# A change to a kernel

A Trainium2 kernel in Tile. Each change is traced through the code before it is run; then its result is given, and at the end why.

## The kernel

This version passes the check below. Parts that the changes do not touch are left out, as marked.

~~~python
from contextlib import ExitStack
import math
import concourse.bass as bass
import concourse.tile as tile
from concourse import mybir
from concourse.masks import make_identity
from concourse._compat import with_exitstack
F32 = mybir.dt.float32
F32R = mybir.dt.float32r
I32 = mybir.dt.int32
BF16 = mybir.dt.bfloat16
AF = mybir.ActivationFunctionType
# ... lines 13 to 16 left out
class EdgePlan:
    def __init__(self, n_nodes, n_tiles, n_free, nb):
# ... lines 19 to 28 left out
        self.inner = [b for b in range(nb) if b not in self.dense]
        self.order = [*self.dense, *self.inner]
        self.each = -(-n_nodes // nb)
        assert self.each < P
        self.first = [b * self.each for b in range(nb)]
        self.size = [min(self.each, n_nodes - n) for n in self.first]
        b0, b1 = self.inner[0], self.inner[-1]
# ... lines 36 to 41 left out
        for k in range(self.groups):
            unit = list(range(self.group0 + EG * k, self.group0 + EG * (k + 1)))
            lo, hi = self.row(window[unit[0]][0]), self.row(window[unit[-1]][1] - 1)
            bs = tuple(b for b in range(lo // P, hi // P + 1) if b in self.inner)
            if len(bs) == 1:
                limits = (bs[0] * P if bs[0] > b0 else 0, (bs[0] + 1) * P if bs[0] < b1 else nb * P)
            else:
                limits = (bs[0] * P + P // 2, bs[1] * P + P // 2)
                assert len(bs) == 2 and limits[0] <= lo and hi < limits[1]
# ... lines 51 to 54 left out
class Plan:
# ... lines 56 to 60 left out
    def op(self, engine, us, fn, after=(), take=(), give=(), lag=0.08, rank=None, order=False, level=None):
        o = Plan.Op()
        o.engine, o.us, o.fn, o.take, o.give, o.lag, o.rank, o.level = engine, us, fn, list(take), list(give), lag, rank, level
        if engine == "PE":
            o.lag = max(lag, Plan.BEHIND)
        o.after = [(a, a.us if order and a.engine == engine else a.us + (0.0 if a.engine == engine == "PE" else a.lag))
# ... lines 67 to 72 left out
    def emit(self):
        for o in reversed(self.ops):
            o.tail = o.us + o.lag + max((b.tail for b in o.nexts), default=0.0)
        order = self.times()
        for o in order:
            if o.fn:
                o.fn()
    def times(self):
        left, order, t = list(self.ops), [], 0.0
        free, buffers, back = {"POOL": 3.0}, dict(self.buffers), []
        ranks = {o: o.rank if o.rank else (4, -o.tail) for o in left}
        key = lambda o: (*(ranks[o] if o.level is None else (o.level, *ranks[o][1:])), o.n)
        while left:
# ... lines 86 to 89 left out
            for o in left:
                if free.get(o.engine, 0.0) > t + 1e-6 or any(buffers[k] < o.take.count(k) for k in o.take):
# ... lines 92 to 96 left out
            for o in can.values():
                if any(buffers[k] < o.take.count(k) for k in o.take):
                    continue
                o.at = t
                for k in o.take:
# ... lines 102 to 105 left out
                order.append(o)
# ... lines 107 to 111 left out
        return order
@with_exitstack
def gnn_layer(ctx, tc, x, edges, edge_groups, firsts, fourths, windows, w_self, w_rel, w_ffn1, w_ffn2, brel_in, rows_in, bf1_in, out, n_edges):
    nc = tc.nc
    N, D = out.shape
    R = w_rel.shape[0]
    F = w_ffn1.shape[1]
    NT = edges.shape[2]
    NB = -(-N // P)
# ... lines 121 to 124 left out
    ep = EdgePlan(N, NT, n_edges - N, NB)
    NG = ep.each
    NC = R * NB
    HOTS = 4
    OUTER = ep.dense
    inner = ep.inner
    B0 = inner[0]
    at_of = {b: n for n, b in enumerate(ep.order)}
    ND = len(OUTER)
    SL = windows.shape[1] // 4
    PE, DVE, ACT = mybir.EngineType.PE, mybir.EngineType.DVE, mybir.EngineType.Activation
    const = ctx.enter_context(tc.tile_pool(name="const", bufs=1))
# ... lines 137 to 165 left out
        nc.sync.dma_start(to, bass.AP(tensor=rows_in.tensor, offset=rows_in.offset + n0,
                                      ap=[[0, P], [1, n1 - n0]]))
# ... lines 168 to 201 left out
    GROUP0, GROUPS = ep.group0, ep.groups
    INNER = len(inner)
# ... lines 204 to 226 left out
    def node_constants():
# ... lines 228 to 231 left out
        for b in range(NB):
            n = ep.size[b]
            nc.vector.tensor_scalar(node_f[:n, at_of[b]:at_of[b] + 1], place[:n], float(ep.first[b]), None, op0=ALU.add)
            if b in inner:
# ... lines 236 to 284 left out
    KEPT = 9
# ... lines 286 to 324 left out
    limits = ep.limits
# ... lines 326 to 357 left out
    before = early.tile([P, 4, NB], F32, name="before")
# ... lines 359 to 367 left out
    def rows_of(table_, at, to, b0=0, b1=NB):
# ... lines 369 to 466 left out
    def group_columns():
# ... lines 468 to 471 left out
        nc.vector.scalar_tensor_tensor(inside, d, float((inner[-1] + 1) * P), wgt_g, op0=ALU.is_lt, op1=ALU.mult)
# ... lines 473 to 477 left out
    QT = 4
    UNIT = SL // 4
# ... lines 480 to 486 left out
    def slot_hots(d, u):
        of = turned_fields[d][:, :, u * UNIT:(u + 1) * UNIT]
        nb_, np_ = UNIT // TB, UNIT // TP
# ... lines 490 to 502 left out
    def slot_sums(d, u, q, low, high, place):
        if (d, u, q) == (d, 0, 0):
            sums_w[OUTER[d]] = const.tile([P, NC, P], F32, tag="sums_w", name=f"sums_w{d}", bufs=2)
# ... lines 506 to 508 left out
        for i in range(QT):
            t = q * QT + i
# ... lines 511 to 513 left out
    def empty_sums(d, u, q, p):
        n0 = 2 * (u * UNIT + q * QT)
        nc.vector.tensor_reduce(
            sums_w[OUTER[d]][:NG + 1, :, n0:n0 + 2 * QT].rearrange("p c (t h) -> p t h c", h=2),
            p[:NG + 1, :QT * 3 * 2 * NC].rearrange("p (t a h c) -> p t h c a", t=QT, a=3, h=2),
# ... lines 519 to 534 left out
    def first_norm(zi, name, got, pool_pow=False):
# ... lines 536 to 540 left out
        def centred():
            got["a"] = edge.tile([P, D], F32, tag="ow", name=f"za_{name}", bufs=OW)
            nc.vector.scalar_tensor_tensor(got["a"], zi, got["mean"], g1_bc, op0=ALU.subtract, op1=ALU.mult)
        def scaled():
            got["x1"] = edge.tile([P, D], F32, tag="ow", name=f"x1_{name}", bufs=OW)
            nc.vector.scalar_tensor_tensor(got["x1"], got["a"], got["t"][:, 1:2], b1_bc, op0=ALU.mult, op1=ALU.add)
        def bias():
# ... lines 548 to 550 left out
        return [("st", "DVE", 0.68, stats_, []), ("mean", "DVE", 0.36, mean_, ["st"])] + rs + [
            ("a", "DVE", 0.70, centred, ["mean"]), ("x1", "DVE", 0.72, scaled, ["a", "r3"]),
            ("bias", "DVE", 0.66, bias, ["x1"])]
# ... lines 554 to 562 left out
    def feed_forward(x1T_b, box, members, name, halves=False):
        cuts = (0, 3 * D // 4, D)
        nn = members[-1][0].stop
        pus = {}
        def up(f):
            pu = pus[f] = ps.tile([P, D], F32, tag="ps", name=f"pu_{name}_{f}")
            for k in range(KD):
                nc.tensor.matmul(pu[:, :nn], w1_sb[:, k, f * P:(f + 1) * P], x1T_b()[:, k, :nn],
                                 start=(k == 0), stop=(k == KD - 1))
        def act(f):
            nc.scalar.activation(box["gT"][:, f, :nn], pus[f][:, :nn], AF.Gelu, bias=bf1[:, f:f + 1])
        def down(i):
            at, zi, xi, store = members[i]
            n = at.stop - at.start
            cols = [slice(*c) for c in zip(cuts, cuts[1:])] if halves else [slice(0, D)]
            po, got = {}, {}
            def part(h, f0, f1):
                c = cols[h]
                w = c.stop - c.start
                if f0 == 0:
                    po[h] = ps.tile([P, D], F32, tag="ps", name=f"po_{name}_{i}_{h}")
                for f in range(f0, f1):
                    nc.tensor.matmul(po[h][:n, :w], box["gT"][:, f, at], w2_sb[:, f, c],
                                     start=(f == 0), stop=(f == KF - 1))
            def summed(h):
                c = cols[h]
                if h == 0:
                    got["y"] = edge.tile([P, D], F32, tag="ow", name=f"y_{name}_{i}", bufs=OW)
                    got["st"] = work.tile([P, 2, 6], F32, tag="bn", name=f"st_y{name}_{i}", bufs=HOTS)
                nc.vector.tensor_add(got["y"][:n, c], po[h][:n, :c.stop - c.start], zi[:n, c])
            def stats_(h):
                nc.vector.bn_stats(got["st"][:n, h, :], got["y"][:n, cols[h]])
            def mean_():
                got["mean"], got["t"] = aggregate(got["st"][:n, :len(cols), :], f"y{name}_{i}")
            def centred():
                got["a"] = edge.tile([P, D], F32, tag="ow", name=f"ya_{name}_{i}", bufs=OW)
                nc.vector.scalar_tensor_tensor(got["a"][:n], got["y"][:n], got["mean"], g2_bc[:n],
                                               op0=ALU.subtract, op1=ALU.mult)
            def scaled():
                for c in (slice(0, 5 * D // 8), slice(5 * D // 8, D)) if halves else cols:
                    nc.vector.scalar_tensor_tensor(got["y"][:n, c], got["a"][:n, c], got["t"][:, 1:2], xi[:n, c],
                                                   op0=ALU.mult, op1=ALU.add)
                    store(got["y"], c)
            n_f = 4 if halves else 2
            parts = [(h, f, f + n_f, n_f * 0.87 * (cols[h].stop - cols[h].start) / D, lambda h=h, f=f: part(h, f, f + n_f))
                     for h in range(len(cols)) for f in range(0, KF, n_f)]
            norm = []
            for h in range(len(cols)):
                w = (cols[h].stop - cols[h].start) / D
                norm.append((f"y{h}", "DVE", 0.66 * w, lambda h=h: summed(h),
                             [f"po{h}", "z"] + ([f"y{h - 1}"] if h else [])))
                norm.append((f"st{h}", "DVE", 0.70 * w, lambda h=h: stats_(h), [f"y{h}"]))
            norm.append(("mean", "DVE", 0.36, mean_, [f"st{h}" for h in range(len(cols))]))
            norm += [] if halves else rsqrt_steps(got, "mean")
            norm.append(("a", "DVE", 0.70, centred, ["mean"]))
            norm += root_steps(got, "mean") if halves else []
            norm.append(("scaled", "DVE", 0.72, scaled, ["a", "r3", "x"]))
            norm.append(("stored", "SP", 0.0, None, ["scaled"]))
            return parts, norm
        return [(lambda f=f: up(f), lambda f=f: act(f)) for f in range(KF)], [down(i) for i in range(len(members))]
    def store_block(b, o, c):
        n, at = ep.size[b], ep.first[b]
        whole = n if n == P else n // 16 * 16
        nc.sync.dma_start(out[at:at + whole, c], o[:whole, c])
        if whole < n:
            nc.scalar.dma_start(out[at + whole:at + n, c], o[whole:n, c])
    MS = 8
    WARM = 8
    ES = 6
    LAND = 3.0
    OHS = 3
    OW = 5
    GT = 2
    GATHER = 1.3
    SLACK = 1.2
    PAUSE = 200
    RUN = 4
    LATER = 0.3
    PARTED = 1, 2
    LA = 3
# ... lines 643 to 650 stand in the diff
        stats = x_stats(0)
        def next_norm(i):
            nonlocal stats
            if i < NB:
                pre_norm(i, stats)
            if i + 1 < NB:
                stats = x_stats(i + 1)
        warm = ps_one.tile([P, D], F32, tag="one", name="warm")
        for _ in range(WARM):
            nc.tensor.matmul(warm, zeros[:, :P], zeros, start=True, stop=True)
        next_norm(0)
        for k, n in ((0, 1), (1, 1), (2, 2)):
            transposed(hT[0][:, k:k + n, :], z[:, 0, k * P:(k + n) * P], f"h0_{k}")
        next_norm(1)
        hots, waiting, later, sums_now = {}, units[:EARLY], [], []
        for r in range(R):
            for i in range(NB):
                def next_transposed():
                    transposed(hT[i + 1], z[:, i + 1, :], f"h{i + 1}")
                    next_norm(i + 2 if i == 0 else i + 3)
                table_rows(r, i, next_transposed if r == 0 and i + 1 < NB else None)
                for d, u, q in sums_now:
                    p = slot_sums(d, u, q, *hots[d, u], ((ps_one, "one"), (ps_acc, "acc"), (ps_add, "add"), (ps_add, "add"))[q % 4])
                    empty_sums(d, u, q, p)
                sums_now = [later.pop(0) for _ in range(min(PER_ROW, len(later)))]
                if r == 0 and i < 3:
                    if i == 0:
                        next_norm(3)
                        find_tiles()
                    rows_of_tiles(2 * i, min(2 * i + 2, NB))
                if (r, i) == (0, 3):
                    find_windows()
                if (r, i) == (1, 0):
                    edge_columns()
                if (r, i) == (1, 1):
                    slot_weights(0, ND)
                    slot_fields()
                if (r, i) == (1, 4):
                    slot_weights(ND, NB)
                    slot_degrees()
# ... lines 691 to 697 stand in the diff
                    hots[d, u] = slot_hots(d, u)
                    later += [(d, u, q) for q in range(UNIT // QT)]
                if (r, i) == (1, NB - 1):
                    group_columns()
                if r == 3 and i < KD:
                    nc.vector.tensor_add(ws_sb[:, i, i * P:(i + 1) * P], ws_sb[:, i, i * P:(i + 1) * P], ident)
                if (r, i) == (3, 0):
                    for g_bc in (g1_bc, g2_bc):
                        nc.vector.tensor_scalar(g_bc, g_bc, 1.0 / RS, None, op0=ALU.mult)
                if (r, i) == FIRST_AT:
                    first_edges()
                    load_first_edges()
                if (r, i) == (2, NB - 1):
                    set_limits(0)
# ... lines 712 to 717 stand in the diff
        for d in range(ND):
            if d not in turned_fields:
                turn_fields(d)
# ... lines 721 to 727 stand in the diff
    at_ = {}
    first_ready = op("DVE", 2.4, first_columns, rank=(0.3,), level=6)
    def read_outside():
        at_["outside"] = nc.values_load(n_out[0:1, 0:1], min_val=0, max_val=8 * P * NT)
    own = {}
    for n, b in enumerate(ep.order):
        first, second, added = self_part(b)
        rank = (2, 0.1 * n) if n < len(OUTER) else (5, n)
        s = op("PE", 1.735, first, take=["ps"], rank=rank)
        s = op("PE", 1.735, second, after=[s], give=["T"], lag=0.25, rank=rank)
        own[b] = op("DVE", 0.68, added, after=[s], give=["ps"], rank=(0.6,) if b in OUTER else None)
    shifted = {}
    for n, b in enumerate(ep.order):
        shifted[b] = op("DVE", 0.69, lambda b=b: nc.vector.tensor_add(xs[:, b, :], xs[:, b, :], b2_bc),
                        after=[own[b]], rank=(0.9, n), level=7)
    acc = {}
    adds = {b: [] for b in range(NB)}
    def pause():
        for _ in range(2):
            nc.gpsimd.memset(zeros[:, :PAUSE], 0.0)
    def gather(j, ms):
        ms[j] = edge.tile([P, D], F32, tag="ms", name=f"ms_{j}", bufs=MS)
        nc.gpsimd.indirect_dma_start(
            out=ms[j], out_offset=None, in_=table[:, :],
            in_offset=bass.IndirectOffsetOnAxis(ap=row_i[:, j:j + 1], axis=0))
    def first_row(j, ms, box):
        box["sum"] = ps_add.tile([P, D], F32, tag="add", name=f"ea_{j}")
        nc.scalar.activation(box["sum"], ms[j], AF.Copy, scale=wgt[:, j:j + 1])
    def high(j, box):
        box["high"] = edge.tile([P, D], F32R, tag="es", name=f"eh_{j}", bufs=ES)
        nc.scalar.copy(box["high"], box["sum"])
    def low(j, box):
        box["low"] = edge.tile([P, D], F32R, tag="es", name=f"el_{j}", bufs=ES)
        nc.vector.tensor_sub(box["low"], box["sum"], box["high"].bitcast(F32))
    def parted(k, units):
        return k % PARTED[1] < PARTED[0] and k + 3 < len(units)
    def row_added(j, ms, box, parts):
        k, q = divmod(j - GROUP0, EG)
        to = box["sum"]
        if q == EG - 1 and not parts:
            to = edge.tile([P, D], F32, tag="es", name=f"es_{j}", bufs=ES)
        nc.vector.scalar_tensor_tensor(to, ms[j], wgt_g[:, k, q - 1:q], box["sum"], op0=ALU.mult, op1=ALU.add)
        box["sum"] = to
    def edge_hots(bs, units, ohs):
        ng, j = len(units), units[0][0]
        ohs[0] = edge.tile([P, G, P], F32R, tag="oh", name=f"oh_{j}", bufs=OHS)
        d, row = (dst_f, node_row[:, bs[0] * P:(bs[0] + 1) * P]) if len(bs) == 1 else (dst_mod, node_row[:, :P])
        d = d[:, j:j + EG * ng].rearrange("p (k q) -> p k q", q=EG)[:, :, 0]
        nc.vector.tensor_tensor(
            ohs[0][:, :ng, :], d.unsqueeze(2).to_broadcast([P, ng, P]),
            row.unsqueeze(1).to_broadcast([P, ng, P]), op=ALU.is_equal)
    def edge_sum(bs, k, q, last, ohs, box):
        first = k == 0
        if first:
            acc[bs] = ps_acc.tile([P, D], F32, tag="acc", name=f"acc{bs[0]}_{len(bs)}")
            if len(bs) == 1:
                nc.tensor.matmul(acc[bs], deg_T[:, bs[0] - B0, :], brel, start=True, stop=False)
                first = False
        if "low" in box:
            nc.tensor.matmul(acc[bs], ohs[0][:, q, :], box["high"], start=first, stop=False)
            nc.tensor.matmul(acc[bs], ohs[0][:, q, :], box["low"], start=False, stop=last)
        else:
            nc.tensor.matmul(acc[bs], ohs[0][:, q, :].bitcast(F32), box["sum"], start=first, stop=last)
    def add_first(b, q, ms):
        nc.vector.scalar_tensor_tensor(z[:, b, :], ms[-b, q], x_on[:, b - B0, q:q + 1], z[:, b, :], op0=ALU.mult, op1=ALU.add)
    def gather_first(b, q, ms):
        ms[-b, q] = edge.tile([P, D], F32, tag="ms", name=f"ms_first{b}_{q}", bufs=MS)
        nc.gpsimd.indirect_dma_start(
            out=ms[-b, q], out_offset=None, in_=table[:, :],
            in_offset=bass.IndirectOffsetOnAxis(ap=x_row[:, b - B0, q:q + 1], axis=0))
    def add_to(b, of, rows_):
        nc.vector.scalar_tensor_tensor(z[rows_, b, :], of()[rows_, :], rdeg[rows_, at_of[b]:at_of[b] + 1], z[rows_, b, :],
                                       op0=ALU.mult, op1=ALU.add)
    H = P // 2
    ms = {}
    g_last, g_before, n = None, None, 0
    for bs, units_ in of_sum.items():
        m, k0 = None, 0
        for b in inner:
            if bs == ((b, b + 1) if b < inner[-1] else (b,)):
                for q in range(EG - 1):
                    g_last = op("POOL", GATHER, lambda b=b, q=q: gather_first(b, q, ms), after=[g_last, first_ready],
                                take=["ms"], lag=LAND, order=True, rank=(0, n))
                    adds[b].append(op("DVE", 0.75, lambda b=b, q=q: add_first(b, q, ms), after=[g_last, own[b]],
                                      give=["ms"], lag=SLACK, rank=(0.3, n)))
        for k, unit in enumerate(units_):
            box, needs, got = {}, [], []
            rank = (0, n)
            if k % G == 0:
                k0 = k
                some = units_[k:k + G]
                ohs = [None]
                hots_op = op("DVE", 0.17 * len(some) + 0.03, lambda bs=bs, some=some, ohs=ohs: edge_hots(bs, some, ohs),
                             after=[g_before], take=["oh"], rank=(0.5, n), level=0.01)
            for j in unit:
                if n and n % RUN == 0:
                    g_last = op("POOL", 0.5, pause, after=[g_last], order=True, rank=rank)
                g_before = g_last
                g_last = op("POOL", GATHER, lambda j=j: gather(j, ms), after=[g_last], take=["ms"], lag=LAND, order=True,
                            rank=rank)
                got.append(g_last)
                n += 1
            h = None
            for q, (j, g) in enumerate(zip(unit, got)):
                whole = q == len(unit) - 1
                if q == 0:
                    h = op("ACT", 0.69, lambda j=j, box=box: first_row(j, ms, box), after=[g],
                           take=["add"], give=["ms"], lag=SLACK, rank=rank)
                else:
                    parts = parted(k, units_)
                    h = op("DVE", 0.75, lambda j=j, box=box, parts=parts: row_added(j, ms, box, parts), after=[g, h],
                           take=["es"] if whole and not parts else [],
                           give=["ms"] + (["add"] if whole and not parts else []), lag=LATER, rank=rank, level=0.2)
                    if whole and parts:
                        h = op("ACT", 0.65, lambda j=j, box=box: high(j, box), after=[h], take=["es"], rank=rank, level=6)
                        h = op("DVE", 0.7, lambda j=j, box=box: low(j, box), after=[h], take=["es"], give=["add"], rank=rank, level=0.1)
            end = unit is units_[-1]
            parts = parted(k, units_)
            m = op("PE", (0.47 if parts else 0.87) + (0.87 if k == 0 and len(bs) == 1 else 0.0), lambda bs=bs, k=k, q=k - k0, end=end, ohs=ohs, box=box: edge_sum(bs, k, q, end, ohs, box),
                   after=[h, hots_op, m], take=["acc"] if k == 0 else [],
                   give=["es"] * (1 + parts) + (["oh"] if unit is some[-1] else []), lag=0.25, rank=rank, level=0.6)
        for q, b in enumerate(bs):
            half_ = slice(0, P) if len(bs) == 1 else slice(H, P) if q == 0 else slice(0, H)
            m = op("DVE", 0.72, lambda b=b, bs=bs, half_=half_: add_to(b, lambda: acc[bs], half_),
                   after=[m, own[b]], give=["acc"] if b == bs[-1] else [], rank=(0.3, n), level=0.45)
            adds[b].append(m)
    def chunk_load(b, c, n):
        t = edge.tile([P, CH, D], F32, tag="tr", name=f"tr_{b}_{c}", bufs=LA)
        kept.update({(b, c + k): t[:, k, :] for k in range(n)})
        nc.sync.dma_start(t[:NG + 1, :n, :], table[c * P:(c + n) * P, :].rearrange("(k p) d -> p k d", p=P)[:NG + 1])
    def chunk_sum(b, c, first, last):
        if first:
            acc[b,] = ps_one.tile([P, D], F32, tag="one", name=f"acc{b}")
        nc.tensor.matmul(acc[b,], sums_w[b][:NG + 1, c, :], kept[(b, c) if (b, c) in kept else c][:NG + 1],
                         start=first, stop=last)
    m, ld, t, here = {b: None for b in OUTER}, None, None, {}
    summed, h, e = {}, None, None
    def weights_of(d):
        nonlocal h, e
        for i, (dd, u) in enumerate(units):
            if dd != d or i < EARLY:
                continue
# ... lines 870 to 882 stand in the diff
        weights_of(d)
        order = (*stay, *range(NC - KEPT)) if d != 1 else (*range(NC - KEPT), *stay)
        for c in order:
            if c not in stay and (b, c) not in here:
                n = min(CH, NC - KEPT - c)
                ld = op("SP", 0.3, lambda b=b, c=c, n=n: chunk_load(b, c, n), after=[ld], take=["tr"], lag=6.2, order=True,
                        rank=(0, i))
                here.update({(b, c + k): ld for k in range(n)})
            first, last = m[b] is None, c == order[-1]
# ... lines 892 to 898 stand in the diff
                op("PE", 0.1, read_outside, after=[t, m[b]], rank=(2, 2.165), level=0.45)
            i += 1
    for b in OUTER:
        adds[b].append(op("DVE", 0.72, lambda b=b: add_to(b, lambda: acc[b,], slice(0, P)),
                          after=[m[b], own[b]], give=["one"], rank=(0.4,)))
    turned = {}
    sums_done = {}
    x1T = {}
    def copy_turned(p, b):
        x1T[b] = const.tile([P, KD, P], F32, tag="T", name=f"x1T_{b}", bufs=NB)
        nc.scalar.copy(x1T[b], p[0])
    for b in range(NB):
        got, dep = {}, adds[b]
        steps = first_norm(z[:, b, :], b, got, pool_pow=(b == inner[-1]))
        made = {}
        for name, eng, us, fn, needs in steps:
# ... lines 915 to 921 stand in the diff
        turned[b] = op("ACT", 0.62, lambda p=p, b=b: copy_turned(p, b), after=[t], take=["T"], give=["ps"], rank=None)
        sums_done[b] = made["bias"]
    d_last = down_last = None
    turned_g2, root_of = [], const.tile([P, 1], F32, name="root_of")
    for blocks in together:
        members, n = [], 0
        last = blocks == together[-1]
        for b in blocks:
            nb_ = ep.size[b]
            members.append((slice(n, n + nb_), z[:, b, :], xs[:, b, :], lambda o, c, b=b: store_block(b, o, c)))
            n += nb_
        box = {}
        def new_gT(box=box, name=blocks[0]):
            box["gT"] = edge.tile([P, KF, P], F32, tag="gT", name=f"gT_{name}", bufs=GT)
        ups, downs = feed_forward(lambda b=blocks[0]: x1T[b], box, members, blocks[0], halves=last)
        gel = []
        for f, (up, act) in enumerate(ups):
            d_last = op("PE", 1.66 if len(blocks) > 1 else 0.89,
                        (lambda up=up, new_gT=new_gT: (new_gT(), up())) if f == 0 else up,
                        after=[turned[b] for b in blocks] + [d_last], take=["ps"] + (["gT"] * 2 if f == 0 else []),
                        give=["T"] if f == KF - 1 else [], rank=None, level=4.5)
            gel.append(op("ACT", 0.46 if len(blocks) > 1 else 0.37, act, after=[d_last], give=["ps"], rank=None))
        if last:
            turned_g2 = [op("DVE", 0.4, lambda: nc.vector.tensor_scalar(g2_bc, g2_bc, -RS / 2, None, op0=ALU.mult),
                            after=turned_g2),
                         op("ACT", 1.5, lambda: nc.scalar.activation(root_of, ones, AF.Sqrt), after=gel)]
        for i, (parts, norm) in enumerate(downs):
            made, d = {}, d_last
            behind = down_last
            for h, f0, f1, us, fn in parts:
                d = op("PE", us, fn, after=gel[f0:f1] + [d, behind], take=["ps"] if f0 == 0 else [],
                       give=["gT"] * (2 // len(downs)) if f1 == KF and h == parts[-1][0] else [], rank=None)
                made[f"po{h}"] = down_last = d
            made["z"] = sums_done[blocks[i]]
# ... lines 956 to 962 stand in the diff
    with tc.manual_schedule(engines={PE, DVE, ACT, mybir.EngineType.Pool, mybir.EngineType.SP}):
        todo.emit()
    with tc.If(at_["outside"] > 0):
        dg = const.tile([P, NB], F32, name="dg_all")
        nc.vector.memset(dg, 0.0)
        nc.vector.memset(z, 0.0)
        nc.vector.tensor_scalar(g2_bc, g2_bc, -2 / RS, None, op0=ALU.mult)
        with tc.For_i(0, NT, 1) as j:
            gi = const.tile([P, 1], I32, name="gi")
            nc.vector.tensor_copy(gi, row_i[:, bass.ds(j, 1)])
            gw = const.tile([P, 2], F32, name="gw")
            nc.vector.tensor_copy(gw[:, 0:1], ed[:, 1, bass.ds(j, 1)])
            gm = edge.tile([P, D], F32, tag="ow", name="gm", bufs=OW)
            nc.gpsimd.indirect_dma_start(
                out=gm, out_offset=None, in_=table[:, :],
                in_offset=bass.IndirectOffsetOnAxis(ap=gi[:, 0:1], axis=0))
            gt = const.tile([P, 1], I32, name="gt")
            nc.vector.tensor_scalar(gw[:, 1:2], typ_f[:, bass.ds(j, 1)], float(NP), float(NG), op0=ALU.mult, op1=ALU.add)
            nc.vector.tensor_copy(gt, gw[:, 1:2])
            gb = edge.tile([P, D], F32, tag="ow", name="gb", bufs=OW)
            nc.gpsimd.indirect_dma_start(
                out=gb, out_offset=None, in_=table[:, :],
                in_offset=bass.IndirectOffsetOnAxis(ap=gt[:, 0:1], axis=0))
            nc.vector.tensor_add(gm, gm, gb)
            nc.vector.tensor_copy(gw[:, 1:2], wgt[:, bass.ds(j, 1)])
            go = edge.tile([P, NP], F32, tag="gT", name="go", bufs=GT)
            nc.vector.tensor_scalar(go, node_row, gw[:, 0:1], gw[:, 1:2],
                                    op0=ALU.is_equal, op1=ALU.mult)
            pd = ps.tile([P, D], F32, tag="ps", name="pd")
            for b in range(NB):
                pg = ps_one.tile([P, D], F32, tag="one", name=f"pg{b}")
                nc.tensor.matmul(pg[:NG], go[:, b * NG:(b + 1) * NG], gm, start=True, stop=True)
                nc.vector.tensor_add(z[:NG, b, :], z[:NG, b, :], pg[:NG])
                nc.tensor.matmul(pd[:NG, b:b + 1], go[:, b * NG:(b + 1) * NG], ones, start=True, stop=True)
            nc.vector.tensor_add(dg[:NG], dg[:NG], pd[:NG, :NB])
        nc.vector.tensor_scalar(dg, dg, 1.0, None, op0=ALU.max)
        nc.vector.reciprocal(dg, dg)
        with tc.For_i(0, NB, 1) as b:
            xb = edge.tile([P, D], F32, tag="ms", name="xb", bufs=MS)
            nc.sync.dma_start(xb, x[bass.ds(b * NG, P), :])
            st = work.tile([P, 6], F32, tag="bn", name="st_again", bufs=HOTS)
            nc.vector.bn_stats(st, xb)
            mean, rt = aggregate(st, "x_again")
            rsqrt_pow(rt)
            zb = edge.tile([P, D], F32, tag="ms", name="zb", bufs=MS)
            nc.vector.tensor_scalar(zb, xb, mean, 0.0, op0=ALU.subtract, op1=ALU.max)
            nc.vector.tensor_add(xb, xb, b2_bc)
            hT_ = const.tile([P, KD, P], F32, tag="T", name="hT_again", bufs=NB)
            transposed(hT_, zb, "h_again")
            pz = ps.tile([P, D], F32, tag="ps", name="pz_again")
            for k in range(KD):
                nc.tensor.matmul(pz, hT_[:, k, :], ws_sb[:, k, :], start=(k == 0), stop=(k == KD - 1))
            nc.vector.scalar_tensor_tensor(zb, pz, rt[:, 1:2], bself_bc, op0=ALU.mult, op1=ALU.add)
            rd = work.tile([P, 1], F32, tag="rd", name="rd")
            nc.vector.tensor_copy(rd, dg[:, bass.ds(b, 1)])
            ext = edge.tile([P, D], F32, tag="ms", name="ext", bufs=MS)
            nc.vector.tensor_copy(ext, z[:, bass.ds(b, 1), :].rearrange("p b d -> p (b d)"))
            nc.vector.scalar_tensor_tensor(zb, ext, rd, zb, op0=ALU.mult, op1=ALU.add)
            got = {}
            for _, _, _, step, _ in first_norm(zb, "again", got):
                step()
            x1T_ = const.tile([P, KD, P], F32, tag="T", name="x1T_again", bufs=NB)
            transposed(x1T_, got["x1"], "x1_again")
            box = {"gT": edge.tile([P, KF, P], F32, tag="gT", name="gT_again", bufs=GT)}
            ups, downs = feed_forward(
                lambda: x1T_, box,
                [(slice(0, P), zb, xb, lambda o, c: nc.sync.dma_start(out[bass.ds(b * NG, NG), :], o[:NG]))], "again")
            for up, act in ups:
                up()
                act()
            for parts, norm in downs:
                for *_, step in parts:
                    step()
                for _, _, _, step, _ in norm:
                    if step:
                        step()
_WS = ["L0_gnn_W_self", "L0_gnn_W_rel", "L0_gnn_W_ffn1", "L0_gnn_W_ffn2"]
_ROWS = ["L0_gnn_b_self", "L0_gnn_ln1_g", "L0_gnn_ln1_b", "L0_gnn_ln2_g",
         "L0_gnn_ln2_b", "L0_gnn_b_ffn2"]
_OUTS = [((625, 512), "float32")]
def kernel(**inputs):
# ... lines 1044 to 1051 left out
    def tiled(v, fill):
        v = _np.concatenate([v, _np.full(nt * P - n_edges, fill, v.dtype)])
        v = v.reshape(nt, P).copy()
        at = slice(ep.group0, ep.group0 + EG * ep.groups)
        v[at] = v[at].reshape(ep.groups, P, EG).transpose(0, 2, 1).reshape(EG * ep.groups, P)
# ... lines 1057 to 1059 left out
    ep = EdgePlan(n_nodes, nt, n_edges - n_nodes, -(-n_nodes // P))
    fields = _np.stack([padded(a["src"], 0), padded(a["dst"], n_nodes - 1), padded(a["edge_type_4"], 0),
                        padded(a["edge_weight"], 0).view(_np.int32)], axis=1)
    fields = fields[ep.group0 * P:(ep.group0 + EG * ep.groups) * P].reshape(ep.groups * P, 4 * EG)
# ... lines 1064 to 1075 left out
    brel = _np.pad(a["L0_gnn_b_rel"], ((0, 0), (0, (P - ep.each - 1) * a["x"].shape[1])))
# ... lines 1077 to 1090 left out
~~~

## The check

Each version is built for the chip and then run in the instruction-level simulator with its race detector on. The run must end, and the outputs must be finite and agree with the reference within bounds. A version can fail by a data race, a semaphore race, a deadlock, NaN or inf, wrong values, a read of memory that it has not written, or a refusal by the build. The simulator fills memory that was never written with NaN and refuses most reads of bytes that still belong to an earlier tile. Tile gives a tile its slot at its first write; tiles of one tag take their slots in the order in which the code first writes them, while other ready work may be reordered; a deadlock over slots is found when the kernel is built.

## Change 1, to the kernel above

~~~diff
--- before.py
+++ after.py
@@ -643,8 +643,8 @@
     CH = 2
     FIRST_AT = (2, 3)
     units = [(d, u) for d in range(ND) for u in range(SL // UNIT)]
-    EARLY = 5
-    PER_ROW = 2
+    EARLY = 7
+    PER_ROW = 3
     with tc.manual_schedule(engines={PE, DVE, ACT, mybir.EngineType.Pool}):
         nc.scalar.activation(gelu_of, ones, AF.Gelu)
         node_constants()
@@ -691,7 +691,7 @@
                     degrees_turned = relation_degrees()
                 if (r, i) == (2, 2):
                     degrees_turned()
-                if (r, i) >= (1, 3) and waiting and len(later) + len(sums_now) <= PER_ROW:
+                if (r, i) >= (1, 3) and waiting and len(later) + len(sums_now) <= UNIT // QT:
                     d, u = waiting.pop(0)
                     if d not in turned_fields:
                         turn_fields(d)
@@ -712,6 +712,7 @@
                     set_limits(1)
                     total_outside = count_outside()
             later_loads(r)
+        assert not waiting
         for d, u, q in sums_now + later:
             p = slot_sums(d, u, q, *hots[d, u], ((ps_one, "one"), (ps_acc, "acc"), (ps_add, "add"), (ps_add, "add"))[q % 4])
             empty_sums(d, u, q, p)
@@ -721,7 +722,7 @@
     early_stack.close()
     edge = ctx.enter_context(tc.tile_pool(name="edge", bufs=3))
     of_sum = ep.of_sum
-    together = [[b] for b in ep.order]
+    together = [[b] for b in (*OUTER[:-1], *inner[:-1], OUTER[-1], inner[-1])]
     G = 4
     todo = Plan(dict(ms=MS, es=ES, oh=OHS, tr=LA, ps=4, acc=1, one=1, add=2, ow=2 * OW, gT=2 * GT, T=0, low=2))
     op = todo.op
@@ -870,13 +871,13 @@
             box = {}
             free = m[OUTER[d - 2]] if d >= 2 and u == 0 else None
             h = op("DVE", 2.9, lambda d=d, u=u, box=box: box.update(hots=slot_hots(d, u)), after=[h], take=["low"],
-                   rank=(0.55, i), level=0.4)
+                   rank=(0.55, i), level=0.18)
             for q in range(UNIT // QT):
                 mm = op("PE", 0.33, lambda d=d, u=u, q=q, box=box: box.update(p=slot_sums(d, u, q, *box["hots"], (ps, "ps"))),
                         after=[h, e, free], take=["ps"], give=["low"] if q == UNIT // QT - 1 else [], lag=0.25,
                         rank=(2, 1 + 0.01 * i), level=0.55)
                 e = op("DVE", 0.57, lambda d=d, u=u, q=q, box=box: empty_sums(d, u, q, box["p"]), after=[mm], give=["ps"],
-                       rank=(0.5, i), level=0.4)
+                       rank=(0.5, i), level=0.18)
             summed[d] = e
     stay, i = list(range(NC - KEPT, NC)), 0
     for d, b in enumerate(OUTER):
@@ -892,7 +893,7 @@
             m[b] = op("PE", 0.87, lambda b=b, c=c, first=first, last=last: chunk_sum(b, c, first, last),
                       after=[m[b], here.get((b, c)), summed.get(d)], take=["one"] if first else [],
                       give=["tr"] if (b, c) in here and (c % CH == CH - 1 or c == NC - KEPT - 1) else [], lag=0.25,
-                      rank=(2, 2 + 0.01 * i), level=4.5)
+                      rank=(2, 2 + 0.01 * i), level=4.4)
             if i == 8:
                 t = op("PE", 0.1, lambda: total_outside(), after=[m[b], first_ready], take=["ps"], give=["ps"], lag=2.0, rank=(2, 2.085))
             if i == 16:
@@ -915,7 +916,7 @@
             made[name] = op(eng, us, fn, after=[made[a] for a in needs] if needs else dep + [own[b]],
                             lag=1.0 if name == "x1" and b != inner[-1] else 0.08, take=["ow"] * (2 if name in ("a", "x1") else 0),
                             give=["ow"] * {"x1": 2, "bias": 1}.get(name, 0),
-                            rank=(0.4,) if b in OUTER and name != "bias" else None)
+                            rank=(0.4, b), level=None if name == "bias" else 0.05)
         p = [None]
         t = op("PE", 0.46, lambda got=got, p=p, b=b: p.__setitem__(0, turn(got["x1"], f"x1_{b}")),
                after=[made["x1"]], take=["ps"], give=["ow"], rank=(1,))
@@ -956,7 +957,7 @@
             made["x"] = shifted[blocks[i]]
             for name, eng, us, fn, needs in norm:
                 made[name] = op(eng, us, fn, after=[made[a] for a in needs] + (turned_g2 if last and name == "mean" else []),
-                                take=["ow"] * (2 if name in ("y0", "a") else 0),
+                                level=0.15 if name[0] == "y" else None, take=["ow"] * (2 if name in ("y0", "a") else 0),
                                 give=["ps"] if name[0] == "y" else ["ow"] * 4 if name == "stored" else [], rank=None)
             if not last:
                 turned_g2.append(made["a"])
~~~

### Trace

1. Hunks in order.
 - `EARLY = 7`, `PER_ROW = 3`: how many units get slot sums inside the table loop, and how many quarters per row. Touches the one-hots and tags "one", "acc", "add" and `sums_w`.
 - The admission test becomes `<= UNIT // QT`.
 - `assert not waiting` runs after the loops.
 - `together` takes the last OUTER block after `inner[:-1]`.
 - `slot_hots` and `empty_sums` in the Plan: level 0.4 to 0.18.
 - `chunk_sum`: level 4.5 to 4.4.
 - First-norm steps: `rank=(0.4, b)`, with level 0.05 unless the step is bias.
 - Feed-forward steps named y*: level 0.15.

2. Numbers. 625 nodes give NB = 5 and each = 125. The loop handles r == 3, and `edge_type_4` suggests R = 4, so NC = 20. `empty_sums` writes `n0 = 2 * (u * UNIT + q * QT)`, 8 columns each time. Filling 128 columns needs SL = 64, UNIT = 16 and UNIT // QT = 4. The product's width is 4*3*2*20 = 480 fp32, within a bank of 512. Four units per d. ND is left out; `d >= 2` and `sums_w` with bufs=2 suggest 3.

3. Run the table loop, units A to G. Each row emits `sums_now`, pops three from `later`, then admits if at most 4 are pending.
 - (1,3): 0 pending, admit A. 
 - (1,4): now A0-A2, later A3; 4 pending, admit B.
 - (2,0): emit A0-A2; now A3,B0,B1, later B2,B3; 5 pending, none admitted.
 - (2,1): emit A3,B0,B1; now B2,B3; 2 pending, admit C.
 - (2,2): emit B2,B3; now C0-C2, later C3; admit D.
 - (2,3): none. (2,4): admit E. (3,0): admit F. (3,1): none. (3,2): emit E3,F0,F1, admit G.
 Seven are admitted, so `waiting` is empty. The assert holds with two rows to spare.

4. Could three units of one-hots be live at once, when the Plan counts `low=2`? C is written at (2,1) after the emission of A3; only B is pending. D comes at (2,2) after B3. G comes at (3,2) after E3, with F2,F3 pending. Never more than two. Under the old constants B was admitted at (2,0) with A2,A3 pending, so an overlap of two units already had to fit. A write of C waits only for work issued earlier, hence no cycle.

5. PSUM for the early sums: quarters map by q % 4 to one, acc, add, add. In (2,1) the run A3,B0,B1 uses add, one, acc. Each `slot_sums` is followed at once by its `empty_sums`, so the next taker of "one" waits for a DVE read already issued. Could `relation_degrees()` at (1,4) hold one of these until `degrees_turned()` at (2,2)? Its body is left out. Old rows (2,0) and (2,1) emitted A0-A3 through one, acc and both add slots in that same interval, and the new rows ask for no other tag.

6. Inputs of the earlier work: B is now built at (1,4), after `slot_weights(ND, NB)` in that row; it is of d = 0, whose weights come at (1,1). E is the first unit of d = 1 and moves `turn_fields(1)` to (2,4), again after `slot_fields()` at (1,1) and `slot_weights(0, ND)`. The body of `turn_fields` is left out. No printed line between (2,4) and the old place (3,1) writes the fields by name.

7. Handover to the Plan. `i < EARLY` skips 0-6. Unit 7 is (1,3), then (2,0) to (2,3). `sums_w[OUTER[1]]` was created early at E, q = 0, so (1,3) adds into an existing tile. For d = 0 nothing is summed in the Plan: `summed.get(0)` is None, and its early sums are already issued. Leftover G quarters are emitted by `for d, u, q in sums_now + later`. At (3,3) G0-G2 are in `sums_now`, at (3,4) they are emitted and G3 moves over, and the tail loop emits G3. All 16+12 early quarters are written once.

8. Third `sums_w` tile: its slot is that of OUTER[0]. `free = m[OUTER[d - 2]]` sits in the `after` list of the unit-0 products, and the emptying follows those. The lower level 0.18 changes choice among ready ops only, not `after`. The slot's last reader, the final `chunk_sum` of OUTER[0], is issued first.

9. Keys. `key` builds `(level, *ranks[o][1:])` plus `o.n`. `(0.4, b)` gives (0.05, b, n), and rank None with level 0.15 gives (0.15, -tail, n). All entries are numbers, so comparisons are legal. The conditional `level=0.15 if name[0] == "y" else None` parses as a keyword before `take`.

10. New FFN order. The last element remains `[inner[-1]]`, so `last` still selects halves, the `g2_bc` scaling and the Sqrt preload. `turned_g2` collects `a` of the four others, whatever their order. Last's `mean` waits for it, and its `a` needs mean; `g2_bc` is therefore scaled after four reads and before the fifth. All blocks appear once: OUTER[:-1], inner[:-1], OUTER[-1], inner[-1]. "T" has NB = 5 slots, given by five `second` ops, so an x1T can be copied early without waiting for an FFN turn.

11. Does a longer wait for OUTER[-1] create a cycle? Its chunk sums use ps_one and have no FFN op in `after`. The FFN of inner blocks depends on `adds` of both edge sums and on own. The PE chain through `d_last` orders ups only. `chunk_sum` at 4.4 now precedes ready ups at 4.5, which only delays the latter.

12. Tag "ow", ten half-units. In first norm, `a` takes 2, `x1` takes 2 and gives 2, then bias and turn give 1 each. Could a half from one block and a half from another be counted as a whole free tile? Yes in principle: A's turn done and B's bias done count as 2 while both tiles are held. A DVE taker placed before A's bias could then wait on itself, if B's turn too stood behind that taker. It needs the other four tiles held at that moment. Bias now ranks 0.4 rather than 4, so it follows its x1 sooner, and the window narrows. The y ops at 0.15 take tiles sooner, yet each needs a finished FFN on PE, about 7 us of ups apiece, so y tiles do not bunch. Five y tiles without any `a` would need every block's FFN done while `a` starves; the last FFN starts after edge work has drained. This is not excluded by a line, but no printed timing leads to it.

13. Race check on z: `st` waits for `adds[b]` and `own[b]`, bias for x1, y0 for `sums_done`. `xs` is covered by `made["x"]`. Priority changes do not remove any of these edges. The stored tile is given back only after the `store` calls are issued, and Tile supplies the semaphore. PSUM "ps" is taken once per half and given by y0 and y1, so the count still balances.

14. Weighing. The schedule fits its assert, live one-hots stay at two, and the sums are complete and singly written. The riskiest new access is C's one-hot write at (2,1) over A's slot, closed by the emission of `sums_now` ahead of the admission test. The remaining risk is a slot cycle over "ow" from the changed Plan order. The forecast is a pass.

Verdict before the run: it passes the check (chance of passing: 82 in 100).

### Result

The version passed the check. It also gave the right result on a Trainium2 chip.

## Why change 1 passed

A near version read memory that it had not written, or went out of bounds:

~~~text
RuntimeError: Attempt to read data for sbuf tensor sums_w1_703 (id: 115) accessed memory that's partially uninitialized
~~~

From that version to this one:

~~~diff
--- before.py
+++ after.py
@@ -692,5 +692,5 @@
                 if (r, i) == (2, 2):
                     degrees_turned()
-                if (r, i) >= (1, 3) and waiting and len(later) + len(sums_now) <= PER_ROW:
+                if (r, i) >= (1, 3) and waiting and len(later) + len(sums_now) <= UNIT // QT:
                     d, u = waiting.pop(0)
                     if d not in turned_fields:
@@ -713,4 +713,5 @@
                     total_outside = count_outside()
             later_loads(r)
+        assert not waiting
         for d, u, q in sums_now + later:
             p = slot_sums(d, u, q, *hots[d, u], ((ps_one, "one"), (ps_acc, "acc"), (ps_add, "add"), (ps_add, "add"))[q % 4])
@@ -722,5 +723,5 @@
     edge = ctx.enter_context(tc.tile_pool(name="edge", bufs=3))
     of_sum = ep.of_sum
-    together = [[b] for b in ep.order]
+    together = [[b] for b in (*OUTER[:-1], *inner[:-1], OUTER[-1], inner[-1])]
     G = 4
     todo = Plan(dict(ms=MS, es=ES, oh=OHS, tr=LA, ps=4, acc=1, one=1, add=2, ow=2 * OW, gT=2 * GT, T=0, low=2))
@@ -871,5 +872,5 @@
             free = m[OUTER[d - 2]] if d >= 2 and u == 0 else None
             h = op("DVE", 2.9, lambda d=d, u=u, box=box: box.update(hots=slot_hots(d, u)), after=[h], take=["low"],
-                   rank=(0.55, i), level=0.4)
+                   rank=(0.55, i), level=0.18)
             for q in range(UNIT // QT):
                 mm = op("PE", 0.33, lambda d=d, u=u, q=q, box=box: box.update(p=slot_sums(d, u, q, *box["hots"], (ps, "ps"))),
@@ -877,5 +878,5 @@
                         rank=(2, 1 + 0.01 * i), level=0.55)
                 e = op("DVE", 0.57, lambda d=d, u=u, q=q, box=box: empty_sums(d, u, q, box["p"]), after=[mm], give=["ps"],
-                       rank=(0.5, i), level=0.4)
+                       rank=(0.5, i), level=0.18)
             summed[d] = e
     stay, i = list(range(NC - KEPT, NC)), 0
@@ -893,5 +894,5 @@
                       after=[m[b], here.get((b, c)), summed.get(d)], take=["one"] if first else [],
                       give=["tr"] if (b, c) in here and (c % CH == CH - 1 or c == NC - KEPT - 1) else [], lag=0.25,
-                      rank=(2, 2 + 0.01 * i), level=4.5)
+                      rank=(2, 2 + 0.01 * i), level=4.4)
             if i == 8:
                 t = op("PE", 0.1, lambda: total_outside(), after=[m[b], first_ready], take=["ps"], give=["ps"], lag=2.0, rank=(2, 2.085))
~~~

The easiest break was an early unit that nobody sums. `weights_of` skips every unit with `i < EARLY`, so the table loop must admit all seven of `units[:EARLY]`.

With three quarters per row, four per unit (`UNIT // QT`, inferred from the left-out `SL`) and R = 4, `<= UNIT // QT` admits at (1,3), (1,4), (2,1), (2,2), (2,4), (3,0) and (3,2): seven. `assert not waiting` turns any shortfall into a build stop, and `sums_now + later` emits the last quarter.

The near version has the same `EARLY = 7` and `PER_ROW = 3`, but tests `<= PER_ROW`. The row after an admission has four quarters pending, so it refuses. Units enter at (1,3), (2,0), (2,2), (2,4), (3,1) and (3,3): six. Unit 6, which is (1, 2), stays in `waiting`, and the Plan skips it too. Its columns 64 to 95 of the d = 1 tile are never written by `empty_sums`, yet `chunk_sum` reads all of `sums_w[b][:NG + 1, c, :]`. The message names `sums_w1_703` as "partially uninitialized", which fits exactly. The deciding rule is in the code: each unit is summed early or in the Plan. The message confirms the read.

The trace in hindsight. Step 3 decided it, by running the admission row by row to seven; step 7 completed it with the 16+12 quarters and the tail. Both recount correctly.

Step 11 is false in "The PE chain through `d_last` orders ups only": `d = d_last` also puts the last up before the first part of each down. This adds no cycle.

Steps 2 and 3 inferred `SL`, R and ND from left-out lines. Steps 5 and 6 left the bodies of `relation_degrees` and `turn_fields` open. Step 12 guessed timings, "about 7 us of ups apiece" among them, since KF is not printed. The result settles the "ow" doubt and the PSUM doubt for this build only; that `assert not waiting` held is also settled.

To carry over. When a change moves a cut-off such as `EARLY` between two phases and paces the first by a budget, run the admission loop to its last row and check that every item the second phase skips was admitted.
